# A change to a kernel

A Trainium2 kernel in raw Bass. Each change is traced through the code before it is run; then its result is given, and at the end why.

## The inputs

From the reference program:

~~~python
kernel_name = 'mk_prb_d1_jaxref_r8_ecc7ff'
_drawn_inputs = setup_inputs
def setup_inputs(seed: int=0):
    np.random.seed(seed)
    _w = jnp.asarray
    def _L0_attn_setup():
        import jax, jax.numpy as jnp
        import numpy as np
        D_MODEL = 256
        N_HEADS = 16
        N_KV = 4
        GROUP = N_HEADS // N_KV
        D_K = D_MODEL // N_HEADS
        D_V = D_MODEL // N_KV
        THETA = 10000.0
        Q_DIM = N_HEADS * D_K
        K_DIM = N_KV * D_K
        V_DIM = N_KV * D_V
        def _apply_rope(t, sin, cos):
            half = t.shape[-1] // 2
            x1, x2 = (t[..., :half], t[..., half:])
            rot = jnp.concatenate([-x2, x1], axis=-1)
            return t * cos + rot * sin
        key = jax.random.key(seed)
        k1, k2, k3 = jax.random.split(key, 3)
        x = jax.random.normal(k1, (2, 256, D_MODEL), dtype=jnp.float32)
        W_attn = jax.random.normal(k2, (D_MODEL, Q_DIM + K_DIM + V_DIM), dtype=jnp.float32) * 0.02
        W_out = jax.random.normal(k3, (N_HEADS * D_V, D_MODEL), dtype=jnp.float32) * 0.02
        b_out = jnp.zeros((D_MODEL,), dtype=jnp.float32)
        return {'x': x, 'W_attn': W_attn, 'W_out': W_out, 'b_out': b_out}
    _L0_attn_in = _L0_attn_setup()
    def _L0_ffn_setup():
        import jax, jax.numpy as jnp
        import numpy as np
        H, I, E, K = (256, 512, 8, 2)
        B, S = (1, 256)
        def _silu_mul(gu):
            d = gu.shape[-1] // 2
            return jax.nn.silu(gu[..., :d]) * gu[..., d:]
        key = jax.random.key(seed)
        ks = jax.random.split(key, 6)
        w_scale = 0.02
        return {'x': jax.random.normal(ks[0], (B, S, H), jnp.float32), 'gate_w': jax.random.normal(ks[1], (H, E), jnp.float32) * w_scale, 'base_gate_up': jax.random.normal(ks[2], (H, 2 * I), jnp.float32) * w_scale, 'base_down': jax.random.normal(ks[3], (I, H), jnp.float32) * w_scale, 'expert_gate_up': jax.random.normal(ks[4], (E, H, 2 * I), jnp.float32) * w_scale, 'expert_down': jax.random.normal(ks[5], (E, I, H), jnp.float32) * w_scale}
    _L0_ffn_in = _L0_ffn_setup()
    _d = {'L0_attn_x': _L0_attn_in['x'], 'L0_attn_W_attn': _L0_attn_in['W_attn'], 'L0_attn_W_out': _L0_attn_in['W_out'], 'L0_attn_b_out': _L0_attn_in['b_out'], 'L0_ffn_gate_w': _L0_ffn_in['gate_w'], 'L0_ffn_base_gate_up': _L0_ffn_in['base_gate_up'], 'L0_ffn_base_down': _L0_ffn_in['base_down'], 'L0_ffn_expert_gate_up': _L0_ffn_in['expert_gate_up'], 'L0_ffn_expert_down': _L0_ffn_in['expert_down']}
    _x0 = _d['L0_attn_x']
    _d['L0_attn_x'] = jax.random.normal(jax.random.fold_in(jax.random.key(seed), 1), (2, 1024, 256), dtype=_x0.dtype)
    del _x0
    return _d
def setup_inputs(seed=0):
    import zlib
    import numpy as np
    out = dict(_drawn_inputs(seed))
    spreads = {'L0_attn_b_out': (0.0, 0.789)}
    factors = {'L0_attn_W_attn': 8.0,
     'L0_attn_W_out': 8.0,
     'L0_ffn_gate_w': 3.873,
     'L0_ffn_expert_gate_up': 3.336,
     'L0_ffn_expert_down': 3.34,
     'L0_ffn_base_gate_up': 8.0,
     'L0_ffn_base_down': 8.0}
    for name, (base, spread) in spreads.items():
        noise = np.random.default_rng([zlib.crc32(name.encode()), seed]).standard_normal(out[name].shape)
        drawn = base * np.exp(spread * noise) if base else spread * noise
        out[name] = jnp.asarray(drawn.astype(out[name].dtype))
    for name, factor in factors.items():
        out[name] = (out[name] * factor).astype(out[name].dtype)
    return out
~~~

## The kernel

This version passes the check below. Parts that the changes do not touch are left out, as marked.

~~~python
from contextlib import ExitStack
import concourse.bass as bass
import concourse.mybir as mybir
P = 128
B, L, D = 2, 1024, 256
NH, NKV, DK, DV = 16, 4, 16, 64
E, I = 8, 512
TOK = B * L
NT = TOK // P
TB = L // P
KC = D // P
IC = I // P
NHK = NH + NKV
QK_COLS = NHK * DK
VG_COLS = NKV * DV + E
XTILES = 2 * NT + E - 1
NF = NT + XTILES
ROWS = NF * P
RING = 4
TAIL = 16
ST = 64
MCOL = 48
PAIRS = NH // 2
GROUPS = B * NKV
QH = 512
QT = QH // P
UNITS = GROUPS * 2 * (L // QH)
# ... lines 28 to 34 left out
def build(nc, x, w_attn, w_out, b_out, gate_w, base_gu, base_dn, exp_gu, exp_dn, consts, out):
    F32, F32R, I32 = mybir.dt.float32, mybir.dt.float32r, mybir.dt.int32
    ALU, ACT, AX = mybir.AluOpType, mybir.ActivationFunctionType, mybir.AxisListType
    ds = bass.ds
    ctx = ExitStack()
    with ctx:
        def sb(name, shape, dt=F32):
            return ctx.enter_context(nc.sbuf_tensor(name, shape, dt))
        def sb_both(name, shape):
            with nc.sbuf_tensor(name + "_r", shape, F32R) as as_r:
                pass
            return sb(name, shape), as_r
        def sem(name):
            return ctx.enter_context(nc.semaphore(name))
        xd = nc.dram_tensor("xd", (ROWS, D), F32, kind="Internal").ap()
        yd = nc.dram_tensor("yd", (ROWS, D), F32, kind="Internal").ap()
# ... lines 51 to 57 stand in the diff
        bias = sb("bias", [P, D])
        ident = cst[:, C_ID:C_ID + P]
        tri = cst[:, C_TRI:C_TRI + P]
        cosT = cst[:, C_COS:C_COS + TB * DK].rearrange("p (t d) -> p t d", d=DK)
        sinT = cst[:, C_SIN:C_SIN + TB * DK].rearrange("p (t d) -> p t d", d=DK)
        tie = cst[:, C_TIE:C_TIE + E * E].rearrange("p (e f) -> p e f", f=E)
        GU, DN = KC * 2 * I, IC * D
        WS = GU + DN
# ... lines 66 to 75 stand in the diff
        xs = mid[:, 0:NT * D].rearrange("p (t d) -> p t d", d=D)
        q_nat = mid[:, 0:4 * QT * P].rearrange("p (r t c) -> p r t c", r=4, t=QT)
        k_nat = mid[:, 2048:2048 + TB * 3 * ST].rearrange("p (t c) -> p t c", t=TB)
        v_nat = mid[:, 3584:3584 + 2 * TB * DV].rearrange("p (r t d) -> p r t d", r=2, t=TB)
        KT_raw, KT = sb_both("KT", [P, 2, 2, L])
        QT_raw, QTs = sb_both("QT", [P, 4, QH])
# ... lines 82 to 89 left out
        xT_hi = sb("xT_hi", [P, 2, D], F32R)
        xT_lo = sb("xT_lo", [P, 2, D], F32R)
        wrk, wrk_r = sb_both("wrk", [P, 2 * (NHK * ST + NKV * DV + 3 * QK_COLS)])
# ... lines 93 to 102 left out
        wo = wrk[:, 0:8 * D].rearrange("p (c d) -> p c d", c=8)
        fx = wrk[:, 2048:2048 + 2 * D].rearrange("p (r d) -> p r d", r=2)
        fy = wrk[:, 2560:2560 + 2 * D].rearrange("p (r d) -> p r d", r=2)
        fa = wrk[:, 3072:3072 + 2 * D].rearrange("p (r d) -> p r d", r=2)
        fb = wrk[:, 3584:3584 + 2 * D].rearrange("p (r d) -> p r d", r=2)
        xt_in = sb("xt_in", [P, 2, D])
        xT = sb("xT", [P, 2, D])
        stats = sb("stats", [P, NT, 6])
        mv = sb("mv", [P, NT, 2])
        veps = sb("veps", [P, NT])
# ... lines 113 to 121 stand in the diff
        best = sb("best", [P, 2, NT])
        wts = sb("wts", [P, 4, NT])
        cum = sb("cum", [P, 2, 8 + NT, E])
        cumt = sb("cumt", [P, 2, 4 + E])
        ntl = sb("ntl", [P, E])
# ... lines 127 to 132 stand in the diff
        eready = sb("eready", [P, XTILES], I32)
        efree = sb("efree", [P, E - RING], I32)
        ps_s = [ctx.enter_context(nc.psum_tensor(f"ps_s{i}", [P, 2 * 512], F32)) for i in range(2)]
# ... lines 136 to 138 left out
        s_cst, s_win, s_wbase, s_bias = sem("cst_in"), sem("w_in_in"), sem("w_base_in"), sem("bias_in")
        s_wexp = [sem(f"w_expert_in{i}") for i in range(E)]
        w_free, w_hi, w_split, b_hi, b_split = sem("w_place_free"), sem("w_high_parts"), sem("w_expert_split"), sem("w_base_high"), sem("w_base_split")
# ... lines 142 to 148 stand in the diff
        a_xtp, a_xt = sem("a_xT_in_psum"), sem("a_xT_ready")
        a_qk, a_vg = sem("a_qk_in_psum"), sem("a_vg_in_psum")
        a_vev = sem("a_v_evacuated")
        a_ra, a_rb = sem("a_rope_cos"), sem("a_rope_sin")
        a_ro, a_hi, a_lo = sem("a_roped"), sem("a_high_part"), sem("a_low_part")
        a_qst = [sem(f"a_qkv_stored{i}") for i in range(2)]
        r_ch, r_sel, r_cnt, r_d, r_e, r_pos = sem("r_chain"), sem("r_selected"), sem("r_counted"), sem("r_diff"), sem("r_exp"), sem("r_pos_ready")
        s_disp = sem("rows_dispatched")
        f_xl = [sem(f"f_x_loaded{i}") for i in range(2)]
        f_xtp, f_xt = sem("f_xT_in_psum"), sem("f_xT_ready")
        f_g, f_u, f_th, f_s, f_h = sem("f_gate_in_psum"), sem("f_up_in_psum"), sem("f_tanh"), sem("f_gate_silu"), sem("f_hidden")
        f_htp, f_ht, f_y, f_ye = sem("f_hT_in_psum"), sem("f_hT_ready"), sem("f_y_in_psum"), sem("f_y_evacuated")
        f_ys = [sem(f"f_y_stored{i}") for i in range(2)]
        t_q = [sem(f"t_q_loaded{i}") for i in range(4)]
        t_k, t_v = sem("t_k_loaded"), [sem(f"t_v_loaded{i}") for i in range(2)]
        t_kpad = sem("t_k_padding")
        t_misc, t_miscev = sem("t_misc_in_psum"), sem("t_misc_evacuated")
        t_p1, t_red, t_negm = sem("t_pass1_in_psum"), sem("t_pass1_reduced"), sem("t_negmax_ready")
        t_s, t_e, t_pv = sem("t_scores_in_psum"), sem("t_exp_done"), sem("t_pv_done")
        t_add, t_sum, t_cev = sem("t_probs_added"), sem("t_probs_summed"), sem("t_ctx_evacuated")
# ... lines 169 to 174 stand in the diff
        o_y = [sem(f"o_rows_picked{i}") for i in range(4)]
# ... lines 176 to 182 stand in the diff
            BODY += [(lu, n) for n in sorted(["T1", "T2", "DEN"] + k, key=lambda n: SLOT[n])]
        def misc_index(it, lu, name):
            if it is None:
                return PRO.index((lu, name)) if lu < 0 else len(PRO) + 4 * len(BODY)
            return it * len(BODY) + (len(PRO) + BODY.index((lu, name)))
        def before_unit(it, lu):
            if it is None:
# ... lines 190 to 192 left out
            return misc_index(it, lu - 1, "K3" if lu % 4 == 2 else "T2") + 1
        def misc_before(it, lu, m):
            return it * len(BODY) + (len(PRO) + len([n for l, n in BODY if l < lu or (l == lu and SLOT[n] <= 2 * m)]))
        FILL_BANK = [4, 5, 7, 4, 5, 4, 7, 5]
        FILL_AGO = [3, 2, 4, 3, 3, 2, 4, 3]
        def misc_of(lu, slot):
            return [n for l, n in BODY if l == lu and SLOT[n] == slot]
        def at(it, lu, per, plus=0):
            return per * lu + plus if it is None else it * (8 * per) + (per * lu + plus)
        YS_ALL = [16 + 16 * ((NF + 1 - h) // 2) for h in range(2)]
# ... lines 203 to 216 left out
        def _(sp):
            sp.dma_start(cst[:, :], consts).then_inc(s_cst, 16)
            xv = x.rearrange("b (t p) d -> p (b t) d", p=P)
            for j in range(4):
                sp.dma_start(xs[:, 4 * j:4 * j + 4, :], xv[:, 4 * j:4 * j + 4, :]).then_inc(s_x[j], 16)
            sp.dma_start(w_in[:, :, 0:QK_COLS + NKV * DV], w_attn.rearrange("(k p) n -> p k n", p=P)).then_inc(s_win, 16)
            sp.dma_start(w_in[:, :, QK_COLS + NKV * DV:], gate_w.rearrange("(k p) n -> p k n", p=P)).then_inc(s_win, 16)
            sp.dma_start(bias[:, :], b_out.partition_broadcast(P)).then_inc(s_bias, 16)
            for b in range(B):
                qb = qd[b * PAIRS * L:(b + 1) * PAIRS * L, :].rearrange("(c t) e -> t c e", c=PAIRS)
                kb = kd[b * NKV // 2 * L:(b + 1) * NKV // 2 * L, :].rearrange("(c t) e -> t c e", c=NKV // 2)
                vb = vd[b * NKV // 2 * L:(b + 1) * NKV // 2 * L, :].rearrange("(c t) e -> t c e", c=NKV // 2)
                with sp.Fori(0, TB // 2) as i:
                    for h in range(2):
# ... lines 231 to 233 left out
                        sp.dma_start(vb[ds(row, P), :, :], v_out[:, h, :].rearrange("p (c d) -> p c d", c=NKV // 2)).then_inc(a_qst[h], 16)
                        sp.wait_ge(a_lo, 2 * t + 2)
                        sp.dma_start(qb[ds(row, P), :, :], stack[:, h, 0:NH, :].rearrange("p (c e) k -> p c (e k)", c=PAIRS)).then_inc(a_qst[h], 16)
                        sp.dma_start(kb[ds(row, P), :, :], stack[:, h, NH:NHK, :].rearrange("p (c e) k -> p c (e k)", e=2)).then_inc(a_qst[h], 16)
            def load_base(n, h):
                sp.wait_ge(f_xtp, n - 1)
                sp.dma_start(xt_in[:, h:h + 1, :], xs[:, ds(n, 1), :]).then_inc(f_xl[h], 16)
            def load_x(n, h):
                sp.wait_ge(f_xtp, n - 1)
                k = n - NT
                split_by = sp.value_load(eready[0:1, k:k + 1] if isinstance(k, int) else eready[0:1, ds(k, 1)],
                                         min_val=1, max_val=E)
                sp.wait_ge(w_split, split_by)
                sp.dma_start(xt_in[:, h, :], xd[ds(n * P, P), :]).then_inc(f_xl[h], 16)
            def store_y(n, h):
                sp.wait_ge(f_ye, n + 1)
                sp.dma_start(yd[ds(n * P, P), :], y_sb[:, h, :]).then_inc(f_ys[h], 16)
# ... lines 251 to 267 left out
            def load_q(v, r):
                sp.dma_start(q_nat[:, r, :, :], qd[ds(v * QH, QH), :].rearrange("(t p) c -> p t c", p=P)).then_inc(t_q[r], 16)
            def load_k(it, g):
                sp.dma_start(k_nat[:, :, ST:2 * ST],
                             kd[ds(it * L + g // 2 * L, L), g % 2 * ST:(g % 2 + 1) * ST].rearrange("(t p) c -> p t c", p=P)).then_inc(t_k, 16)
            def load_v(it, g):
                sp.dma_start(v_nat[:, g % 2, :, :],
# ... lines 275 to 281 stand in the diff
            load_k(0, 0)
            load_v(0, 0)
            move_xy(NF - 2 - (NT + 18) - 1, NT + 18)
# ... lines 285 to 287 left out
            for h in range(2):
                sp.wait_ge(f_ys[h], YS_ALL[h])
# ... lines 290 to 292 left out
            with sp.Fori(0, UNITS // 8) as it:
                for lu in range(8):
                    sp.wait_ge(t_misc, before_unit(it, lu))
                    load_q(at(it, lu, 1, 4), lu % 4)
                    if lu % 4 == 0:
                        sp.wait_ge(t_pv, at(it, lu, 8, 8))
                        load_v(it, lu // 4 + 1)
                    if lu % 4 == 2:
# ... lines 301 to 307 stand in the diff
                half, q0 = divmod(tb, QT)
                if t == 0:
# ... lines 310 to 321 stand in the diff
                sp.dma_start(fx[:, t % 2, :], xo[t]).then_inc(o_in[t % 2], 16)
                sp.dma_start(fy[:, t % 2, :], yd[t * P:(t + 1) * P, :]).then_inc(o_in[t % 2], 16)
        @block.gpsimd
        def _(pool):
            nc.gpsimd.memset(zero[:, :], 0.0).then_inc(s_mem, 1)
# ... lines 327 to 335 left out
            for t in range(2):
                nc.gpsimd.tensor_scalar(xt_in[:, t, :], xs[:, t, :], 1.0, 0.0, ALU.mult, ALU.add).then_inc(a_xl, 1)
            for b in range(B):
                with pool.Fori(0, TB // 2 - b) as i:
                    for h in range(2):
                        t = i * 2 + (b * TB + h)
                        pool.wait_ge(a_xtp, t + 1)
                        pool.wait_ge(a_xn, t + 3)
                        nc.gpsimd.tensor_tensor(xt_in[:, h:h + 1, :], xs[:, ds(t + 2, 1), :], zero[:, :].unsqueeze(1), ALU.add).then_inc(a_xl, 1)
                        pool.wait_ge(a_hi, 2 * t + 2)
                        nc.gpsimd.tensor_tensor(stack[:, h, 0:NH, 2 * DK:3 * DK].bitcast(F32R), roped[:, h, 0:NH, :],
                                                stack[:, h, 0:NH, 0:DK], ALU.subtract).then_inc(a_lo, 1)
                        nc.gpsimd.tensor_tensor(stack[:, h, NH:, DK:2 * DK].bitcast(F32R), roped[:, h, NH:, :],
# ... lines 349 to 362 stand in the diff
                pool.wait_ge(s_wexp[e], 32)
                nc.gpsimd.tensor_scalar(hi, raw, 1.0, 0.0, ALU.mult, ALU.add).then_inc(w_hi, 1)
                pool.wait_ge(w_hi, e + 1)
# ... lines 366 to 372 stand in the diff
                    pool.indirect_dma_start(xd, bass.IndirectOffsetOnAxis(ap=pos[:, s, t:t + 1], axis=0),
                                            xs[:, t, :], None).then_inc(s_disp, 16)
            pool.wait_ge(r_tab, 3)
            for e in range(RING, E):
                tiles = pool.value_load(efree[0:1, e - RING:e - RING + 1], min_val=NT, max_val=NF)
                pool.wait_ge(f_y, tiles)
                nc.gpsimd.tensor_tensor(nought[:, :], nought[:, :], nought[:, :], ALU.add).then_inc(w_free, 1)
                pool.wait_ge(w_free, e - RING + 1)
                o = e % RING * 2 * WS + WS
                pool.dma_start(big[:, o:o + GU].rearrange("p (k n) -> p k n", k=KC),
                               exp_gu[e].rearrange("(k p) n -> p k n", p=P)).then_inc(s_wexp[e], 16)
                pool.dma_start(big[:, o + GU:o + WS].rearrange("p (k n) -> p k n", k=IC),
                               exp_dn[e].rearrange("(k p) n -> p k n", p=P)).then_inc(s_wexp[e], 16)
                split(e)
            pool.wait_ge(s_disp, 16 * 2 * NT)
            pool.wait_ge(f_xtp, NT)
# ... lines 389 to 397 stand in the diff
                    for a, (first, kt) in enumerate([(0, 1), (2, 3), (None, 4), (None, 5), (None, 6), (None, 7)]):
                        pool.wait_ge(t_e, at(it, lu, 8, kt + 3))
                        o = acc[:, u2, a % 2, :, :]
                        if first is None:
                            pool.wait_ge(t_add, at(it, lu, 6, 6 + a - 1))
                            nc.gpsimd.tensor_tensor(o, o, probs[:, kt, :, :], ALU.add).then_inc(t_add, 1)
                        else:
                            if a == 0:
                                if lu:
                                    pool.wait_ge(t_misc, misc_index(it, lu - 1, "DEN") + 1)
# ... lines 408 to 421 stand in the diff
                o = e * 2 * WS + WS
                act.dma_start(big[:, o:o + GU].rearrange("p (k n) -> p k n", k=KC),
                              exp_gu[e].rearrange("(k p) n -> p k n", p=P)).then_inc(s_wexp[e], 16)
                act.dma_start(big[:, o + GU:o + WS].rearrange("p (k n) -> p k n", k=IC),
                              exp_dn[e].rearrange("(k p) n -> p k n", p=P)).then_inc(s_wexp[e], 16)
            for h in range(2):
                act.sem_inc(a_qst[h], 16)
# ... lines 429 to 434 stand in the diff
            def std_of(q):
                act.wait_ge(s_veps, q + 1)
# ... lines 437 to 443 left out
            act.sem_inc(a_vg, 2)
            act.sem_inc(a_ro, 2)
            def a_xT_out(t, h):
                act.wait_ge(a_xtp, t + 1)
                act.wait_ge(a_vg, t + 1)
                nc.scalar.activation(xT[:, h, :], bank[5 * h][:, 0:D], ACT.Copy).then_inc(a_xt, 1)
            def a_out(t, h, stored):
                act.wait_ge(a_vg, t + 3)
                act.wait_ge(a_qst[h], stored)
                nc.scalar.activation(v_out[:, h, :], bank[3 + h][:, 0:NKV * DV], ACT.Copy)
                nc.scalar.activation(lg[:, ds(t, 1), :], bank[3 + h][:, NKV * DV:VG_COLS].unsqueeze(1), ACT.Copy).then_inc(a_vev, 1)
                act.wait_ge(a_ro, t + 3)
                nc.scalar.activation(stack[:, h, 0:NH, 0:2 * DK].rearrange("p h (c k) -> p h c k", c=2).bitcast(F32R),
                                     roped[:, h, 0:NH, :].unsqueeze(2).to_broadcast([P, NH, 2, DK]), ACT.Copy).then_inc(a_hi, 1)
                nc.scalar.activation(stack[:, h, NH:, 0:4 * DK].rearrange("p h (c k) -> p h c k", c=2)[:, :, :, 0:DK].bitcast(F32R),
                                     roped[:, h, NH:, :].unsqueeze(2).to_broadcast([P, NKV, 2, DK]), ACT.Copy).then_inc(a_hi, 1)
# ... lines 460 to 472 left out
                if q in (1, 2):
                    load_expert(q - 1)
# ... lines 475 to 486 stand in the diff
            def tanh(n, h):
                act.wait_ge(f_g, n + 1)
# ... lines 489 to 502 left out
            for n in range(1, 5):
# ... lines 504 to 507 left out
                k0, k1 = XTILES * (n - 1) // 4, XTILES * n // 4
                act.dma_start(xd[TOK + k0 * P:TOK + k1 * P, :].rearrange("(k p) d -> p k d", p=P),
# ... lines 510 to 515 stand in the diff
                    act_step(i * 2 + (n0 + h), 1 - h)
            def ev_misc(it, lu, name):
                act.wait_ge(t_misc, misc_index(it, lu, name) + 1)
                if name == "T1":
                    dst = QT1[:, (lu + 3) % 2, :]
# ... lines 521 to 527 stand in the diff
                    k = int(name[1])
                    dst = KT[:, g2, k // 2, (k % 2) * 512:(k % 2 + 1) * 512]
                nc.scalar.activation(dst, ps_misc, ACT.Copy).then_inc(t_miscev, 1)
# ... lines 531 to 545 left out
            with act.Fori(0, UNITS // 8) as it:
                for lu in range(8):
                    for m in range(4):
                        for name in misc_of(lu, 2 * m):
                            ev_misc(it, lu, name)
                        for kt in (2 * m, 2 * m + 1):
                            act.wait_ge(t_s, at(it, lu, 8, kt + 1))
                            act.wait_ge(t_pv, at(it, lu, 8, kt + 1))
                            act.wait_ge(t_add, at(it, lu, 6, ADDS[kt]))
                            nc.scalar.activation(probs[:, kt, :, :], ps_s[kt % 2][:, :].rearrange("p (h q) -> p h q", h=2),
# ... lines 556 to 570 stand in the diff
                act.wait_ge(o_done, t + 1)
                act.dma_start(ov[t], fb[:, t % 2, :]).then_inc(o_st[t % 2], 16)
            for h in range(2):
                act.wait_ge(o_st[h], 16 + 16 * (NT // 2))
        @block.vector
        def _(dve):
            def layer_norm(q):
# ... lines 578 to 580 left out
                for t in tiles:
                    nc.vector.bn_stats(stats[:, t, :], xs[:, t, :]).then_inc(s_bn, 1)
# ... lines 583 to 586 left out
                nc.vector.tensor_scalar(veps[:, four], mv[:, four, 1], EPS, None, ALU.add).then_inc(s_veps, 1)
# ... lines 588 to 590 left out
                for t in tiles:
                    nc.vector.tensor_scalar(xs[:, t, :], xs[:, t, :], mv[:, t, 0:1], rstd[:, t:t + 1],
                                            ALU.subtract, ALU.mult).then_inc(a_xn, 1)
# ... lines 594 to 596 left out
            for q in range(4):
                if q in (1, 2):
                    layer_norm(q + 1)
                with dve.Fori(0, 2) as i:
                    for h in range(2):
# ... lines 602 to 606 left out
                        cs = cosT[:, ds(tb, 1), :].to_broadcast([P, NHK, DK])
                        sn = sinT[:, ds(tb, 1), :].to_broadcast([P, NHK, DK])
                        nc.vector.tensor_tensor(rope_a[:, h, :, :], qk, cs, ALU.mult).then_inc(a_ra, 1)
                        nc.vector.tensor_tensor(rope_b[:, h, :, 0:H2], qk[:, :, H2:], sn[:, :, 0:H2], ALU.mult).then_inc(a_rb, 1)
                        nc.vector.tensor_tensor(rope_b[:, h, :, H2:], qk[:, :, 0:H2], sn[:, :, H2:], ALU.mult).then_inc(a_rb, 1)
# ... lines 612 to 614 left out
                        nc.vector.tensor_tensor(roped[:, h, :, :], rope_a[:, h, :, :], rope_b[:, h, :, :], ALU.add).then_inc(a_ro, 1)
# ... lines 616 to 619 left out
            def gate_silu(n, h):
                dve.wait_ge(f_th, n + 1)
                V.scalar_tensor_tensor(gate_s[:, h, :], gate_t[:, h, :], 1.0, bank[1 + 2 * h], ALU.add, ALU.mult).then_inc(f_s, 1)
            def gate_up(n, h):
                dve.wait_ge(f_s, n + 1)
                dve.wait_ge(f_u, n + 1)
                V.scalar_tensor_tensor(hid[:, h, :], gate_s[:, h, :], 0.5, bank[2 + 2 * h], ALU.mult, ALU.mult).then_inc(f_h, 1)
            def low_xT(n, h):
                dve.wait_ge(f_xt, n + 1)
                V.tensor_tensor(xT_lo[:, h, :], bank[0][:, 0:D], xT_hi[:, h, :].bitcast(F32), ALU.subtract).then_inc(f_xtl, 1)
# ... lines 630 to 632 left out
            def ev_y(n, h):
                dve.wait_ge(f_y, n + 1)
                V.tensor_copy(y_sb[:, h, :], bank[6][:, 0:D]).then_inc(f_ye, 1)
# ... lines 636 to 658 left out
            def route_select():
# ... lines 660 to 663 left out
                V.tensor_tensor(sel[:, 2, :, :], sel[:, 0, :, :], sel[:, 1, :, :], ALU.add).then_inc(r_sel, 1)
# ... lines 665 to 670 left out
            def route_counts():
# ... lines 672 to 674 left out
                src = 0
                for sh in (1, 2, 4, 8):
                    link(V.tensor_tensor(cum[:, 1 - src, 8:, :], cum[:, src, 8:, :], cum[:, src, 8 - sh:8 + NT - sh, :], ALU.add))
                    src = 1 - src
# ... lines 679 to 689 left out
            def route_experts():
                cm2 = r_eq[:, 0:XTILES * E].rearrange("p (k e) -> p k e", e=E)
                link(V.tensor_tensor(cm2, cumt[:, x_end, 4:].unsqueeze(1).to_broadcast([P, XTILES, E]),
                                     cst[:, C_TIX:C_TIX + XTILES].unsqueeze(2).to_broadcast([P, XTILES, E]), ALU.is_le))
                link(V.tensor_reduce(etf[:, :], cm2, AX.X, ALU.add))
                link(V.tensor_scalar(etf[:, :], etf[:, :], float(E - 1), None, ALU.min))
                eq = r_eq[:, 0:XTILES]
                link(V.tensor_scalar(eq, etf[:, :], float(RING), -float(RING), ALU.is_ge, ALU.mult))
                V.tensor_tensor(eslot[:, :], etf[:, :], eq, ALU.add).then_inc(r_tab, 1)
                V.tensor_scalar(eready[:, :], etf[:, :], 1.0, None, ALU.add).then_inc(r_tab, 1)
                V.tensor_scalar(efree[:, :], cumt[:, x_end, 4:4 + E - RING], float(NT), None, ALU.add).then_inc(r_tab, 1)
            def route_slots():
                link(V.tensor_tensor(ntl[:, :], cumt[:, x_end, 4:], ntl[:, :], ALU.subtract))
                link(V.tensor_scalar(ntl[:, :], ntl[:, :], float(P), float(TOK), ALU.mult, ALU.add))
                link(V.tensor_tensor(slotf[:, :, :], cum[:, c_end, 8:, :], tmp[:, :, :], ALU.subtract))
                link(V.tensor_tensor(slotf[:, :, :], slotf[:, :, :], pre, ALU.add))
                link(V.tensor_tensor(slotf[:, :, :], slotf[:, :, :], ntl[:, :].unsqueeze(1).to_broadcast([P, NT, E]), ALU.add))
            def route_positions():
                for s in range(2):
                    link(V.tensor_tensor(tmp[:, :, :], sel[:, s, :, :], slotf[:, :, :], ALU.mult))
                    link(V.tensor_reduce(posf[:, s, :], tmp[:, :, :], AX.X, ALU.add))
                    V.tensor_copy(pos[:, s, :], posf[:, s, :]).then_inc(r_pos, 1)
# ... lines 712 to 714 left out
            for n, part in enumerate(between):
# ... lines 716 to 720 left out
                if n:
                    dve.wait_ge(f_ys[(n - 1) % 2], (n - 1) // 2 * 16 + 16)
# ... lines 723 to 725 left out
            with dve.Fori(0, (NF - TAIL - n0) // 2) as i:
                for h in range(2):
# ... lines 728 to 732 left out
                    dve.wait_ge(f_ys[(n0 + h - 1) % 2], i * 16 + ((n0 + h - 1) // 2 * 16 + 16))
                    ev_y(n - 1, (n0 + h - 1) % 2)
            def reduce(it, lu, j):
                dve.wait_ge(t_p1, at(it, lu + 2, 16, j + 1))
                V.tensor_reduce(mpart[:, lu % 2, j:j + 1], ps_misc if it is None else bank[FILL_BANK[j % 8]], AX.X, ALU.max).then_inc(t_red, 1)
            def negmax(it, lu):
                dve.wait_ge(t_red, at(it, lu + 2, 16, 16))
                V.tensor_reduce(q_nat[:, (lu + 2) % 4, :, :].rearrange("p t (e c) -> p t e c", e=2)[:, :, :, MCOL].bitcast(F32R),
                                mpart[:, lu % 2, :].rearrange("p (t e k) -> p t e k", e=2, k=2),
                                AX.X, ALU.max, negate=True).then_inc(t_negm, 1)
            def invert(it, lu, c):
                if c == 0:
# ... lines 745 to 754 stand in the diff
                V.tensor_tensor(a[:, 0, :, :], a[:, 0, :, :], a[:, 1, :, :], ALU.add).then_inc(t_sum, 1)
            def dve_gap(n, gap):
                item, _ = gaps.get((n, gap), ((0, ""), None))
                if not isinstance(item[1], str):
                    reduce(None, *item)
                    if item[1] == 15:
                        negmax(None, item[0])
            for n in range(NF - TAIL, NF):
# ... lines 763 to 769 left out
                dve.wait_ge(f_ys[(n - 1) % 2], (n - 1) // 2 * 16 + 16)
                ev_y(n - 1, (n - 1) % 2)
                dve_gap(n, 2)
            low_hT(NF - 1, (NF - 1) % 2)
            dve.wait_ge(f_ys[(NF - 1) % 2], (NF - 1) // 2 * 16 + 16)
            ev_y(NF - 1, (NF - 1) % 2)
# ... lines 776 to 801 stand in the diff
                ins.then_inc(o_f, 1)
                dve.wait_ge(o_f, f[0])
            dve.wait_ge(s_bias, 16)
            for t in range(NT):
                h = t % 2
# ... lines 807 to 813 stand in the diff
                dve.wait_ge(o_st[h], 16 * (t // 2 + 1))
                V.tensor_tensor(fb[:, h, :], fa[:, h, :], bank[h][:, 0:D], ALU.add).then_inc(o_done, 1)
        @block.tensor
        def _(pe):
# ... lines 818 to 821 left out
            def a_xT_in(t, h):
                pe.wait_ge(a_xl, t + 1)
                for k in range(KC):
                    last = tr(bank[5 * h][:, k * P:(k + 1) * P], xt_in[:, h, k * P:(k + 1) * P], ident)
                last.then_inc(a_xtp, 1)
            def a_project(t, h):
                pe.wait_ge(a_xt, t + 1)
                pe.wait_ge(a_ro, t + 1)
                for k in range(KC):
                    last = mm(bank[1 + h][:, 0:QK_COLS], xT[:, h, k * P:(k + 1) * P], w_in[:, k, 0:QK_COLS],
                              start=k == 0, stop=k == KC - 1)
                last.then_inc(a_qk, 1)
                for k in range(KC):
                    last = mm(bank[3 + h][:, 0:VG_COLS], xT[:, h, k * P:(k + 1) * P], w_in[:, k, QK_COLS:],
# ... lines 836 to 849 left out
            def x_T(n, h, l):
                if l is None:
                    pe.wait_ge(a_xl, NT + n + 1)
# ... lines 853 to 857 left out
                for k in range(KC):
                    last = tr(bank[0][:, k * P:(k + 1) * P], xt_in[:, h, k * P:(k + 1) * P], ident)
# ... lines 860 to 940 left out
            def misc(it, lu, name):
                pe.wait_ge(t_miscev, misc_index(it, lu, name)) if not (it is None and (lu, name) == PRO[0]) else None
                if it is not None:
                    pe.wait_ge(t_red, at(it, lu + 2, 16, 4 * ((SLOT[name] + 1) // 2) - 1))
# ... lines 945 to 950 left out
                elif name == "T2":
                    v = lu + 1
                    pe.wait_ge(t_negm, at(it, v, 1, 1))
                    for j in range(QT):
                        last = tr(ps_misc[:, j * P:(j + 1) * P], q_nat[:, v % 4, j, :], ident)
                elif name == "DEN":
                    pe.wait_ge(t_sum, at(it, lu, 1, 1))
# ... lines 958 to 960 left out
                else:
# ... lines 962 to 965 left out
                    c0 = ST * (1 - var)
# ... lines 967 to 969 left out
            def fill(it, lu, j):
                qt, e, kc = j // 4, j // 2 % 2, j % 2
                if it is not None:
                    pe.wait_ge(t_red, at(it, lu + 2, 16, j - FILL_AGO[j % 8] + 1))
# ... lines 974 to 978 left out
                mm(ps_misc if it is None else bank[FILL_BANK[j % 8]], QT1[:, lu % 2, qt * P:(qt + 1) * P], KT[:, g2, e, kc * 512:(kc + 1) * 512],
                   start=True, stop=True).then_inc(t_p1, 1)
            def scores(it, lu, kt):
                pe.wait_ge(t_e, at(it, lu, 8, kt + 1))
# ... lines 983 to 989 left out
            def weighted(it, lu, kt, start, stop):
                g2 = lu // 4 % 2
                for e in range(2):
                    last = mm(ps_ctx[e * DV:(e + 1) * DV, :], v_nat[:, g2, kt, :], probs[:, kt, e, :], start=start, stop=stop)
                last.then_inc(t_pv, 1)
            def pe_gap(n, gap):
                item, before = gaps.get((n, gap), (None, None))
                if item is None:
                    return
                if before is not None and not isinstance(before[1], str):
                    pe.wait_ge(t_red, at(None, before[0] + 2, 16, before[1] + 1))
                elif before is not None:
# ... lines 1002 to 1012 left out
                e0, e1 = e1, e2
            h_T(NF - 1, (NF - 1) % 2)
# ... lines 1015 to 1021 stand in the diff
                for lu in range(8):
                    for m in range(4):
# ... lines 1024 to 1031 left out
                        if m == 0:
                            pe.wait_ge(t_e, at(it, lu, 8, 2))
                            weighted(it, lu - 1, 6, False, False)
                            weighted(it, lu - 1, 7, False, True)
                        else:
                            pe.wait_ge(t_e, at(it, lu, 8, 2 * m + 2))
                            if m == 1:
                                pe.wait_ge(t_cev, at(it, lu, 1, 1))
# ... lines 1040 to 1044 left out
            pe.wait_ge(t_e, 8 * UNITS + 2)
            weighted(None, UNITS - 1, 6, False, False)
            weighted(None, UNITS - 1, 7, False, True)
            pe.wait_ge(t_sum, UNITS + 1)
            pe.wait_ge(t_miscev, len(PRO) + 4 * len(BODY))
            pe.wait_ge(t_red, 16 * (UNITS + 2))
            for e in range(2):
                last = mm(ps_misc[e * DV:(e + 1) * DV, :], ones[:, 0:DV], acc[:, 1, 0, e, :], start=True, stop=True)
            last.then_inc(t_misc, 1)
            pe.wait_ge(o_w, 16)
            for t in range(NT):
# ... lines 1056 to 1059 left out
                for c in range(PAIRS):
                    last = mm(bank[h][:, 0:D], ct[:, t % 4, c, :], wo[:, c, :], start=c == 0, stop=c == PAIRS - 1)
                last.then_inc(o_mm, 1)
    return nc
def make_consts():
# ... lines 1065 to 1069 left out
    ang = np.arange(L, dtype=np.float32)[:, None] * inv[None, :]
# ... lines 1071 to 1091 left out
        args.append(nc.dram_tensor(name, a.shape, mybir.dt.from_np(a.dtype), kind="ExternalInput").ap())
# ... lines 1093 to 1098 left out
~~~

## The check

Each version is built for the chip and then run in the instruction-level simulator with its race detector on. The run must end, and the outputs must be finite and agree with the reference within bounds. A version can fail by a data race, a semaphore race, a deadlock, NaN or inf, wrong values, a read of memory that it has not written, or a refusal by the build. The simulator fills memory that was never written with NaN and refuses most reads of bytes that still belong to an earlier tile.

## Change 1, to the kernel above

~~~diff
--- before.py
+++ after.py
@@ -51,7 +51,7 @@
         qd = nc.dram_tensor("qd", ((GROUPS + 1) * 2 * L, P), F32, kind="Internal").ap()
         kd = nc.dram_tensor("kd", ((GROUPS // 2 + 1) * L, 2 * ST), F32, kind="Internal").ap()
         vd = nc.dram_tensor("vd", ((GROUPS // 2 + 1) * L, 2 * DV), F32, kind="Internal").ap()
-        cd = nc.dram_tensor("cd", ((UNITS + 1) * P, QH), F32, kind="Internal").ap()
+        cd = nc.dram_tensor("cd", ((UNITS + 2) * P, QH), F32, kind="Internal").ap()
         cst = sb("cst", [P, C_ALL])
         zero = sb("zero", [P, D])
         ones = sb("ones", [P, P])
@@ -66,10 +66,9 @@
         big, ring = sb_both("big", [P, RING * 2 * WS + WS])
         probs = big[:, 0:8 * 2 * QH].rearrange("p (k h q) -> p k h q", k=8, h=2)
         acc = big[:, 8192:12288].rearrange("p (u a h q) -> p u a h q", u=2, a=2, h=2)
-        ctx_raw = big[:, 12288:13312].rearrange("p (r q) -> p r q", r=2)
-        ctx_nrm = big[:, 13312:14336].rearrange("p (r q) -> p r q", r=2)
-        den = big[:, 14336:14848]
-        rden = big[:, 14848:15360]
+        ctx_nrm = big[:, 12288:13312].rearrange("p (r q) -> p r q", r=2)
+        y_stage = big[:, 13312:15360]
+        y_pick_rows = big[:, 15360:15360 + NT * 2 * D]
         y_pick = big[:, 15360:15360 + NT * 2 * D].rearrange("p (t s d) -> p t s d", t=NT, s=2)
         ct = big[:, 23552:27648].rearrange("p (r c q) -> p r c q", r=4, c=8)
         mid = sb("mid", [P, 4608])
@@ -113,9 +112,12 @@
         std = sb("std", [P, NT])
         rstd = sb("rstd", [P, NT])
         mpart = sb("mpart", [P, 2, QT * 2 * 2])
+        den = xT[:, :, :].rearrange("p r c -> p (r c)")
         lg = sb("lg", [P, NT, E])
         r_gt = sb("r_gt", [P, NT * E * E])
         r_eq = sb("r_eq", [P, NT * E * E])
+        rden = r_gt[:, 0:QH]
+        ctx_raw = r_eq[:, 0:2 * QH].rearrange("p (r q) -> p r q", r=2)
         rank = sb("rank", [P, NT, E])
         sel = sb("sel", [P, 3, NT, E])
         tmp = sb("tmp", [P, NT, E])
@@ -127,6 +129,7 @@
         slotf = sb("slotf", [P, NT, E])
         posf = sb("posf", [P, 2, NT])
         pos = sb("pos", [P, 2, NT], I32)
+        pos_now = sb("pos_now", [P, 8], I32)
         etf = sb("etf", [P, XTILES])
         nought = sb("nought", [P, 1])
         eslot = sb("eslot", [P, XTILES], I32)
@@ -142,7 +145,7 @@
         r_tab, f_xtl, f_htl = sem("r_tables_ready"), sem("f_xT_low_ready"), sem("f_hT_low_ready")
         s_x = [sem(f"x_in{i}") for i in range(4)]
         s_mem = sem("constants_set")
-        s_zero = sem("scratch_zeroed")
+        s_zero, s_tail = sem("slots_zeroed"), sem("tails_zeroed")
         s_bn, s_mv, s_veps, s_std, s_rstd = sem("bn_done"), sem("mv_done"), sem("veps_done"), sem("std_done"), sem("rstd_done")
         a_xn = sem("a_xn_ready")
         a_xl = sem("a_xn_tile")
@@ -169,6 +172,8 @@
         t_rd, t_nrm = sem("t_den_inverted"), sem("t_ctx_normalised")
         t_cst = [sem(f"t_ctx_stored{i}") for i in range(2)]
         t_set = sem("t_standin_set")
+        o_pick = sem("o_rows_in_place")
+        o_now = sem("o_slots_copied")
         o_w = sem("o_w_in")
         o_in = [sem(f"o_tile_in{i}") for i in range(2)]
         o_ct = [sem(f"o_ctx_in{i}") for i in range(4)]
@@ -176,7 +181,7 @@
         o_mm, o_f, o_done = sem("o_in_psum"), sem("o_chain"), sem("o_ready")
         o_st = [sem(f"o_stored{i}") for i in range(2)]
         PRO = [(-3, "T1"), (-3, "K0"), (-3, "K1"), (-3, "K2"), (-3, "K3"), (-2, "T1"), (-1, "T1"), (-1, "T2")]
-        SLOT = {"T1": 0, "K0": 1, "K2": 1, "DEN": 3, "T2": 5, "K1": 6, "K3": 6}
+        SLOT = {"T1": 0, "K0": 1, "K2": 1, "T2": 3, "DEN": 5, "K1": 6, "K3": 6}
         BODY = []
         for lu in range(8):
             k = {0: ["K0", "K1"], 1: ["K2", "K3"]}.get(lu % 4, [])
@@ -275,7 +280,7 @@
                              vd[ds(it * L + g // 2 * L, L), g % 2 * DV:(g % 2 + 1) * DV].rearrange("(t p) c -> p t c", p=P)).then_inc(t_v[g % 2], 16)
             for h in range(2):
                 sp.wait_ge(a_qst[h], 16 + 48 * (NT // 2))
-            sp.wait_ge(s_zero, 16 * 7)
+            sp.wait_ge(s_tail, 16 * 3)
             sp.wait_ge(f_xtp, NT)
             for v in range(4):
                 load_q(v, v)
@@ -301,7 +306,10 @@
                         sp.wait_ge(t_misc, misc_index(it, lu - 1, "K3") + 1)
                         load_k(it, lu // 4 + 2)
                     sp.wait_ge(t_nrm, at(it, lu, 1, 3))
-                    sp.dma_start(cd[ds(at(it, lu, 1) * P, P), :], ctx_nrm[:, (lu + 1) % 2, :]).then_inc(t_cst[(lu + 1) % 2], 16)
+                    sp.dma_start(cd[ds(at(it, lu, 1) * P, P), :], ctx_nrm[:, lu % 2, :]).then_inc(t_cst[lu % 2], 16)
+                for j in range(4):
+                    sp.wait_ge(o_y[j], it * 32 + 32)
+                sp.dma_start(y_pick_rows[:, ds(it * (8 * D), 8 * D)], y_stage).then_inc(o_pick, 16)
             xo = x.rearrange("b (t p) d -> (b t) p d", p=P)
             for t in range(NT):
                 b, tb = divmod(t, TB)
@@ -310,12 +318,14 @@
                     for h in range(2):
                         sp.wait_ge(t_cst[h], 16 + 16 * (UNITS // 2))
                 if t == TB:
-                    sp.wait_ge(t_nrm, UNITS + 3)
-                    sp.dma_start(cd[UNITS * P:(UNITS + 1) * P, :], ctx_nrm[:, 1, :]).then_inc(t_cst[1], 16)
-                    sp.wait_ge(t_cst[1], 16 + 16 * (UNITS // 2 + 1))
+                    for h in range(2):
+                        sp.wait_ge(t_nrm, UNITS + 3 + h)
+                        sp.dma_start(cd[(UNITS + h) * P:(UNITS + h + 1) * P, :], ctx_nrm[:, h, :]).then_inc(t_cst[h], 16)
+                    for h in range(2):
+                        sp.wait_ge(t_cst[h], 16 + 16 * (UNITS // 2 + 1))
                 if t >= 4:
                     sp.wait_ge(o_mm, t - 3)
-                src = cd[P * (1 + b * 16):P * (1 + (b + 1) * 16), :].rearrange("(c s p) q -> s p c q", s=2, p=P)
+                src = cd[P * (2 + b * 16):P * (2 + (b + 1) * 16), :].rearrange("(c s p) q -> s p c q", s=2, p=P)
                 sp.dma_start(ct[:, t % 4, :, :], src[half, :, :, q0 * P:(q0 + 1) * P]).then_inc(o_ct[t % 4], 16)
                 if t >= 2:
                     sp.wait_ge(o_done, t - 1)
@@ -349,14 +359,13 @@
                                                 stack[:, h, NH:, 0:DK], ALU.subtract).then_inc(a_lo, 1)
             for t in (NT - 2, NT - 1):
                 h = t % 2
+                pool.wait_ge(a_xtp, t + 1)
+                nc.gpsimd.tensor_scalar(xt_in[:, h, :], xs[:, h, :], 1.0, 0.0, ALU.mult, ALU.add).then_inc(a_xl, 1)
                 pool.wait_ge(a_hi, 2 * t + 2)
                 nc.gpsimd.tensor_tensor(stack[:, h, 0:NH, 2 * DK:3 * DK].bitcast(F32R), roped[:, h, 0:NH, :],
                                         stack[:, h, 0:NH, 0:DK], ALU.subtract).then_inc(a_lo, 1)
                 nc.gpsimd.tensor_tensor(stack[:, h, NH:, DK:2 * DK].bitcast(F32R), roped[:, h, NH:, :],
                                         stack[:, h, NH:, 0:DK], ALU.subtract).then_inc(a_lo, 1)
-            for t in range(2):
-                pool.wait_ge(a_xtp, NT - 1 + t)
-                nc.gpsimd.tensor_scalar(xt_in[:, t, :], xs[:, t, :], 1.0, 0.0, ALU.mult, ALU.add).then_inc(a_xl, 1)
             def split(e):
                 o = e % RING * 2 * WS
                 hi, lo, raw = ring[:, o:o + WS], ring[:, o + WS:o + 2 * WS], big[:, o + WS:o + 2 * WS]
@@ -366,7 +375,7 @@
                 nc.gpsimd.tensor_tensor(lo, raw, hi.bitcast(F32), ALU.subtract).then_inc(w_split, 1)
             for e in range(RING):
                 split(e)
-            pool.wait_ge(s_zero, 16 * 7)
+            pool.wait_ge(s_zero, 16 * 4)
             pool.wait_ge(r_pos, 2)
             for t in range(NT):
                 for s in range(2):
@@ -389,9 +398,14 @@
             nc.gpsimd.memset(k_nat[:, :, 0:ST], 0.0).then_inc(t_kpad, 1)
             nc.gpsimd.memset(k_nat[:, :, 2 * ST:], 0.0).then_inc(t_kpad, 1)
             nc.gpsimd.memset(v_nat[:, 1, :, :], 0.0).then_inc(t_set, 1)
+            nc.gpsimd.memset(den, 1.0).then_inc(t_set, 1)
+            nc.gpsimd.memset(rden, 1.0).then_inc(t_set, 1)
+            nc.gpsimd.memset(ctx_raw[:, 0, :], 1.0).then_inc(t_set, 1)
             pool.wait_ge(f_y, NF)
             nc.gpsimd.memset(acc[:, 1, :, :, :], 1.0).then_inc(t_set, 1)
             pool.sem_inc(t_add, 6)
+            for h in range(2):
+                pool.wait_ge(f_ys[h], YS_ALL[h])
             with pool.Fori(0, UNITS // 8) as it:
                 for lu in range(8):
                     u2 = lu % 2
@@ -408,14 +422,12 @@
                                 else:
                                     pool.wait_ge(t_misc, it * len(BODY) + len(PRO))
                             nc.gpsimd.tensor_tensor(o, probs[:, first, :, :], probs[:, kt, :, :], ALU.add).then_inc(t_add, 1)
-            for h in range(2):
-                pool.wait_ge(f_ys[h], YS_ALL[h])
-            for t in range(NT):
-                for s in range(2):
-                    pool.indirect_dma_start(y_pick[:, t, s, :], None, yd,
-                                            bass.IndirectOffsetOnAxis(ap=pos[:, s, t:t + 1], axis=0)).then_inc(o_y[t % 4], 16)
-                if t >= 3:
-                    pool.wait_ge(o_y[(t - 3) % 4], 32 * ((t - 3) // 4 + 1))
+                    nc.gpsimd.tensor_copy(pos_now[:, lu:lu + 1], pos[:, lu % 2, ds(it * 4 + lu // 2, 1)]).then_inc(o_now, 1)
+                    pool.wait_ge(o_now, at(it, lu, 1, 1))
+                    if lu == 0:
+                        pool.wait_ge(o_pick, it * 16 + 16)
+                    pool.indirect_dma_start(y_stage[:, lu * D:(lu + 1) * D], None, yd,
+                                            bass.IndirectOffsetOnAxis(ap=pos_now[:, lu:lu + 1], axis=0)).then_inc(o_y[lu // 2], 16)
         @block.scalar
         def _(act):
             def load_expert(e):
@@ -429,6 +441,7 @@
                 act.sem_inc(f_ys[h], 16)
                 act.sem_inc(t_cst[h], 16)
                 act.sem_inc(o_st[h], 16)
+            act.sem_inc(o_pick, 16)
             act.sem_inc(t_e, 2)
             act.sem_inc(t_pv, 5)
             act.sem_inc(t_nrm, 2)
@@ -475,12 +488,6 @@
             a_xT_out(NT - 1, 1)
             a_out(NT - 2, 0, 16 + 48 * (NT // 2 - 1))
             a_out(NT - 1, 1, 16 + 48 * (NT // 2 - 1))
-            act.dma_start(qd[GROUPS * 2 * L:, :].rearrange("(k p) d -> p k d", p=P),
-                          zero[:, 0:P].unsqueeze(1).to_broadcast([P, 2 * L // P, P])).then_inc(s_zero, 16)
-            act.dma_start(kd[GROUPS // 2 * L:, :].rearrange("(k p) d -> p k d", p=P),
-                          zero[:, 0:2 * ST].unsqueeze(1).to_broadcast([P, L // P, 2 * ST])).then_inc(s_zero, 16)
-            act.dma_start(vd[GROUPS // 2 * L:, :].rearrange("(k p) d -> p k d", p=P),
-                          zero[:, 0:2 * DV].unsqueeze(1).to_broadcast([P, L // P, 2 * DV])).then_inc(s_zero, 16)
             def ev_xT(n, h):
                 act.wait_ge(f_xtp, n + 1)
                 nc.scalar.activation(xT_hi[:, h, :], bank[0][:, 0:D], ACT.Copy).then_inc(f_xt, 1)
@@ -510,6 +517,12 @@
                               zero[:, :].unsqueeze(1).to_broadcast([P, k1 - k0, D])).then_inc(s_zero, 16)
                 if n > 2:
                     load_expert(n - 1)
+            act.dma_start(qd[GROUPS * 2 * L:, :].rearrange("(k p) d -> p k d", p=P),
+                          zero[:, 0:P].unsqueeze(1).to_broadcast([P, 2 * L // P, P])).then_inc(s_tail, 16)
+            act.dma_start(kd[GROUPS // 2 * L:, :].rearrange("(k p) d -> p k d", p=P),
+                          zero[:, 0:2 * ST].unsqueeze(1).to_broadcast([P, L // P, 2 * ST])).then_inc(s_tail, 16)
+            act.dma_start(vd[GROUPS // 2 * L:, :].rearrange("(k p) d -> p k d", p=P),
+                          zero[:, 0:2 * DV].unsqueeze(1).to_broadcast([P, L // P, 2 * DV])).then_inc(s_tail, 16)
             n0 = 5
             with act.Fori(0, (NF - TAIL - n0) // 2) as i:
                 for h in range(2):
@@ -521,7 +534,7 @@
                 elif name == "T2":
                     dst = QT2[:, (lu + 1) % 2, :]
                 elif name == "DEN":
-                    act.wait_ge(t_nrm, at(it, lu, 1, 2))
+                    act.wait_ge(t_rd, at(it, lu, 4, 2))
                     dst = den
                 else:
                     g2 = 0 if lu < 0 else (lu // 4 + 1) % 2
@@ -556,15 +569,15 @@
                                                  ACT.Exp, scale=SCALE).then_inc(t_e, 1)
                         if m == 0:
                             act.wait_ge(t_pv, at(it, lu, 8, 8))
-                            act.wait_ge(t_nrm, at(it, lu, 1, 1))
+                            act.wait_ge(t_nrm, at(it, lu, 1, 2))
                             nc.scalar.activation(ctx_raw[:, (lu + 1) % 2, :], ps_ctx, ACT.Copy).then_inc(t_cev, 1)
                         for name in misc_of(lu, 2 * m + 1):
                             ev_misc(it, lu, name)
             act.wait_ge(t_pv, 8 * UNITS + 8)
-            act.wait_ge(t_nrm, UNITS + 1)
+            act.wait_ge(t_nrm, UNITS + 2)
             nc.scalar.activation(ctx_raw[:, 1, :], ps_ctx, ACT.Copy).then_inc(t_cev, 1)
             act.wait_ge(t_misc, len(PRO) + 4 * len(BODY) + 1)
-            act.wait_ge(t_nrm, UNITS + 2)
+            act.wait_ge(t_rd, 4 * UNITS + 2)
             nc.scalar.activation(den, ps_misc, ACT.Copy).then_inc(t_miscev, 1)
             ov = out.rearrange("b (t p) d -> (b t) p d", p=P)
             for t in range(NT):
@@ -745,10 +758,10 @@
                     dve.wait_ge(t_miscev, misc_index(it, lu, "DEN") + 1)
                 V.reciprocal(rden[:, c * P:(c + 1) * P], den[:, c * P:(c + 1) * P]).then_inc(t_rd, 1)
             def normalise(it, lu):
-                dve.wait_ge(t_rd, at(it, lu, 4, 4))
-                dve.wait_ge(t_cev, at(it, lu, 1, 1))
-                dve.wait_ge(t_cst[(lu + 1) % 2], 16 * (lu // 2) + 16 if it is None else it * 64 + (16 * (lu // 2) + 16))
-                V.tensor_tensor(ctx_nrm[:, (lu + 1) % 2, :], ctx_raw[:, (lu + 1) % 2, :], rden, ALU.mult).then_inc(t_nrm, 1)
+                dve.wait_ge(t_rd, at(it, lu, 4, 2))
+                dve.wait_ge(t_cev, min(lu, UNITS) + 1 if it is None else at(it, lu, 1, 1))
+                dve.wait_ge(t_cst[lu % 2], 16 * (lu // 2) + 16 if it is None else it * 64 + (16 * (lu // 2) + 16))
+                V.tensor_tensor(ctx_nrm[:, lu % 2, :], ctx_raw[:, lu % 2, :], rden, ALU.mult).then_inc(t_nrm, 1)
             def total(it, lu):
                 dve.wait_ge(t_add, at(it, lu, 6, 6))
                 a = acc[:, (lu - 1) % 2, :, :, :]
@@ -776,26 +789,32 @@
             dve.wait_ge(w_split, E)
             V.memset(probs[:, 6, :, :], 1.0).then_inc(t_set, 1)
             V.memset(probs[:, 7, :, :], 1.0).then_inc(t_set, 1)
-            dve.wait_ge(t_set, 4)
+            dve.wait_ge(t_set, 7)
             with dve.Fori(0, UNITS // 8) as it:
                 for lu in range(8):
                     for m in range(4):
                         for j in range(4 * m, 4 * m + 4):
                             reduce(it, lu, j)
                         if m == 0:
+                            invert(it, lu, 2)
+                            invert(it, lu, 3)
+                        if m == 1:
                             total(it, lu)
                         if m == 2:
+                            normalise(it, lu)
+                        if m == 3:
+                            negmax(it, lu)
                             invert(it, lu, 0)
                             invert(it, lu, 1)
-                        if m == 3:
-                            negmax(it, lu)
-                            invert(it, lu, 2)
-                            invert(it, lu, 3)
-                            normalise(it, lu)
-            total(None, UNITS)
-            for c in range(4):
-                invert(None, UNITS, c)
-            normalise(None, UNITS)
+            for lu in (UNITS, UNITS + 1):
+                invert(None, lu, 2)
+                invert(None, lu, 3)
+                if lu == UNITS:
+                    total(None, lu)
+                normalise(None, lu)
+                if lu == UNITS:
+                    invert(None, lu, 0)
+                    invert(None, lu, 1)
             f = [0]
             def olink(ins):
                 f[0] += 1
@@ -807,7 +826,7 @@
                 dve.wait_ge(o_in[h], 32 * (t // 2 + 1))
                 olink(V.tensor_tensor(fa[:, h, :], fx[:, h, :], fy[:, h, :], ALU.add))
                 olink(V.tensor_tensor(fa[:, h, :], fa[:, h, :], bias[:, :], ALU.add))
-                dve.wait_ge(o_y[t % 4], 32 * (t // 4 + 1))
+                dve.wait_ge(o_pick, 16 + 16 * (UNITS // 8))
                 olink(V.scalar_tensor_tensor(fa[:, h, :], y_pick[:, t, 0, :], wts[:, 2, t:t + 1], fa[:, h, :], ALU.mult, ALU.add))
                 olink(V.scalar_tensor_tensor(fa[:, h, :], y_pick[:, t, 1, :], wts[:, 3, t:t + 1], fa[:, h, :], ALU.mult, ALU.add))
                 dve.wait_ge(o_mm, t + 1)
@@ -1015,7 +1034,7 @@
             pe.wait_ge(f_ye, NF - 1)
             down(NF - 1, (NF - 1) % 2, e0)
             pe.wait_ge(f_ye, NF)
-            pe.wait_ge(t_set, 4)
+            pe.wait_ge(t_set, 7)
             pe.wait_ge(t_red, 32)
             weighted(None, -1, 7, True, False)
             with pe.Fori(0, UNITS // 8) as it:
~~~

### Trace

1. Hunks in order.
- `cd` grows to `UNITS + 2` rows of P. In `big`, `ctx_nrm` moves to 12288, `y_stage` takes 13312:15360, and `y_pick_rows` names the bytes of `y_pick`.
- `den` moves onto `xT`, `rden` onto `r_gt[:, 0:512]`, `ctx_raw` onto `r_eq[:, 0:1024]`. `pos_now` is new.
- New semaphores: `s_tail`, `o_pick`, `o_now`. `SLOT` exchanges T2 and DEN (3 and 5).
- SP: waits on `s_tail`, stores `ctx_nrm[lu % 2]`, copies `y_stage` to `y_pick_rows` once per trip, makes two tail stores, shifts `src` by one row.
- Pool: `xt_in` copies move earlier, `s_zero` wait is 64, three memsets are added, and gathers move into the loop.
- ACT: pre-increments `o_pick`, moves the tail zeroing, changes the waits for `den` and `ctx_raw`.
- DVE: normalisation is one unit later, inverts are split over two units, `t_set` is 7, and the final wait is on `o_pick`. PE: `t_set` is 7.

2. Sizes. UNITS = 8·2·2 = 32, so the loops have 4 trips. `y_stage` is 8·256 = 2048 columns, exactly 13312 to 15360. `y_pick_rows` is 8192 columns and trip 3 writes 6144:8192. `xT` has 512 columns for `den`; `r_gt` and `r_eq` have 16·64 = 1024 columns each. `pos_now` costs 32 bytes per partition.

3. Does each gathered row land where `y_pick` reads it? At (it, lu) the slot is `pos[:, lu % 2, it * 4 + lu // 2]`, and the row goes to column (8it+lu)·256 after SP's copy. `y_pick[:, t, s]` is at (2t+s)·256 with t = 4it + lu//2 and s = lu%2, which is the same column. The int32 copy on Pool is exact for these small indices.

4. Zeroing counts. The loop `for n in range(1, 5)` gives four DMAs on `s_zero`, total 64, and the three moved DMAs give `s_tail` 48. Both waits ask for the full sum, so no partial DMA completion can satisfy them.

5. Pool's moved copies. For t = 14 the wait is `a_xtp` 15, and for t = 15 it is 16, the same values as before. Could Pool then block `a_lo` for tile 14 in a cycle? PE's `a_xT_in` needs only `a_xl`, already 16 after the loop, and `a_project(14)` needs `a_ro` 15, which with the pre-increment of 2 means tile 12. No cycle appears.

6. Who owns the aliased bytes? Pool memsets `den`, `rden` and `ctx_raw[0]` after `f_xtp` NT and `r_tab` 3. `f_xtp` NT follows every `a_project` on PE, and the Trainium skill's TensorE page states that matmuls complete in program order, so `xT` is free. `r_tab` 3 comes after the last printed uses of `r_eq`. The remaining routing uses of `r_gt` are in left-out lines.

7. `t_set`: Pool gives `v_nat`, `den`, `rden`, `ctx_raw`, `acc` = 5, and DVE gives 2. Both waits of 7 need all of them. `ctx_raw[1]` has no memset, but ACT writes it at lu 0 before `normalise(0, 1)` reads it.

8. Inverts, first trips. At lu 0, m 0, chunks 2 and 3 bring `t_rd` to 2; `normalise` waits 2; at m 3 chunks 0 and 1 bring it to 4. At lu 1, m 0, it reaches 6 and `normalise` waits 4+2 = 6. ACT's `den` write at lu waits 4lu+2, so the old chunks 2 and 3 have been read. DEN(lu) carries the sum of unit lu-1, used by `normalise(lu+1)`, which reads raw slot (lu+1)%2, the evacuation of unit lu-1. Numerator and denominator match.

9. `ctx_raw` reuse. The evacuation at lu writes slot (lu+1)%2 and waits `t_nrm` lu+2, meaning `normalise(lu-1)`, the last reader, is complete. `normalise(lu)` waits `t_cev` lu+1, stronger than required. It runs at m 2 and that evacuation at m 0, so no circular wait arises.

10. `ctx_nrm` and `cd`. Unit u lands in row u+2, matching `P * (2 + b * 16)`. `normalise(32)` and `(33)` wait `t_cst` 272, the pre-increment plus 16 stores. The tail stores wait `t_nrm` 35 and 36, then `t_cst` 288 on both. Batch 0 needs rows 2 to 17 only, stored inside the loop.

11. Tail. Chunks 2 and 3 at lu 32 bring `t_rd` to 130, `total` gives `t_sum` 33, and PE makes the last DEN. ACT's final evacuation waits `t_nrm` 34, given by `normalise(31)`, then `den` waits 130. `normalise(32)` needs `t_cev` 33; chunks 0 and 1 wait the last `t_miscev`; chunks 2 and 3 bring 134, which `normalise(33)` waits for. It ends.

12. Slots. T2 at slot 3 waits `t_red` 7 in its unit and DEN at slot 5 waits 11, following the same rule by slot; DVE's `total` at m 1 precedes the reduces of m 2. T2 needs `negmax(lu-1)`, issued in the previous unit. ACT's `QT2` write comes after a `t_s` wait of unit lu, so PE has finished unit lu-1's scores, the old reader. `before_unit` still names the last misc it needs: T2, or K3 at slot 6.

13. Gather handshake. SP waits each `o_y` at 32it+32, two full DMAs. Pool at lu 0 waits `o_pick` 16it+16, so `y_stage` is not overwritten before the copy, and no later DMA shares `o_y` with a pending wait. Pool at unit 7 needs nothing SP issues after that wait: the q loads run four units ahead. No deadlock.

14. Is `pos_now[:, 0:1]` safe? At it 1, lu 0 the `tensor_copy` into it stands before `pool.wait_ge(o_pick, ...)`, while the gather of it 0, lu 0 used it for offsets. No printed semaphore tells Pool that this gather finished. The later columns are covered by that wait. The skill's DMA page says Pool's own Q7 cores compute SWDGE descriptors, so the offsets are consumed on the issuing engine, eight units earlier on the same queue. The Trainium skill does not say when the offset read counts as ended, so a data race remains possible here.

15. The final reads of `y_pick` wait `o_pick` 80 = 16 + 4·16, all copies. Gathers of `yd` follow both `YS_ALL` waits, and `y_stage` bytes are free after `f_y` NF.

16. Weighing. All counts, rows and slots close. The riskiest new access is the rewrite of `pos_now[:, 0:1]`, which rests on the descriptors having been generated on Pool's queue before it; for `y_stage`, `pool.wait_ge(o_pick, it * 16 + 16)` closes the reuse. A pass is the likelier forecast, with a data race on `pos_now` as the main alternative.

Verdict before the run: it passes the check (chance of passing: 66 in 100).

### Result

The version failed with a data race.

~~~text
RaceCondition: Single-core race (core 0)
WRITE(pos_now) without proper synchronization with prior op READ(pos_now) that updates o_rows_picked0 to 16, but this WRITE only waited on o_rows_picked0 >= 0.
Prior Instruction I-1115 :  PL DMACopy out=[dt.float32@big_set+13312:[[27648, 128], [1, 256]]] in=[dt.float32@yd_set:[[256, 7040], [1, 256]], dt.int32@pos_now_set:[[8, 128], [1, 1]], R[Pool_last_index_1113]] queue=qPoolDynamic mode=Copy oob_is_err=True cce_op=AluOpType.bypass single_packet=False ant_dge_precooked=False  update:S[o_rows_picked0]+=16
Current Instruction I-1096 :  PL TensorCopy out=[dt.int32@pos_now_set:[[8, 128], [1, 1]]] in=[dt.int32@pos_set:R[Pool_tmp_1101][[32, 128], [1, 1]]]  update:S[o_slots_copied]++1
~~~

## Trying a fix

Step 14: the READ is trip 0's unit-0 gather, adding 16 to `o_rows_picked0`; the WRITE is trip 1's `tensor_copy` to `pos_now[:, 0:1]`, counting 0 of them. Queue order gives no cover. The wait on `o_pick`, which implies that gather's completion, must precede the copy.

~~~diff
--- before.py
+++ after.py
@@ -423,8 +423,8 @@
                                     pool.wait_ge(t_misc, it * len(BODY) + len(PRO))
                             nc.gpsimd.tensor_tensor(o, probs[:, first, :, :], probs[:, kt, :, :], ALU.add).then_inc(t_add, 1)
+                    if lu == 0:
+                        pool.wait_ge(o_pick, it * 16 + 16)
                     nc.gpsimd.tensor_copy(pos_now[:, lu:lu + 1], pos[:, lu % 2, ds(it * 4 + lu // 2, 1)]).then_inc(o_now, 1)
                     pool.wait_ge(o_now, at(it, lu, 1, 1))
-                    if lu == 0:
-                        pool.wait_ge(o_pick, it * 16 + 16)
                     pool.indirect_dma_start(y_stage[:, lu * D:(lu + 1) * D], None, yd,
                                             bass.IndirectOffsetOnAxis(ap=pos_now[:, lu:lu + 1], axis=0)).then_inc(o_y[lu // 2], 16)
~~~

SP issues trip it's copy only after all four `o_y` reach 32it+32, so Pool's wait for `o_pick` at 16(it+1)+16 orders all eight gathers before any column of `pos_now` is rewritten. Trip 0 passes on ACT's pre-increment. No count changes, and SP's copy needs nothing from Pool's next trip, so no cycle appears. What remains is a second fault in later trips or the rearranged tail, which the first stop may have hidden. Chance of passing: 83 in 100.

The patched version failed with a data race.

~~~text
RaceCondition: Single-core race (core 0)
WRITE(r_gt) without proper synchronization with prior op READ(r_gt) which is DVE instruction #1220, but this WRITE is only synchronized with DVE instructions through #1219.
Prior Instruction I-4301 : DVE TensorTensor wait:S[t_ctx_stored0]>=272 out=[dt.float32@big_set+12288:[[27648, 128], [1, 512]]] in=[dt.float32@r_eq_set:[[1024, 128], [1, 512]], dt.float32@r_gt_set:[[1024, 128], [1, 512]]] op=AluOpType.mult  update:S[t_ctx_normalised]++1
Current Instruction I-4303 : DVE Reciprocal wait:S[t_misc_evacuated]>=137 out=[dt.float32@r_gt_set:[[1024, 128], [1, 128]]] in=[dt.float32@xT_set:[[512, 128], [1, 128]]]  update:S[t_den_inverted]++1
~~~

### A second try, on top of the first

The first fault is gone; the run now stops at another, in DVE's tail. `normalise(None, UNITS)`, DVE #1220, reads all of `rden`, which lies on `r_gt`, and adds to `t_nrm`. `invert(None, UNITS, 0)` then rewrites columns 0:128. Its wait of 137 on `t_miscev` (8 + 4·32 + 1) covers the last `den` write, which ACT makes after `t_rd` 130, so it proves DVE only through #1219. Change 1's tail put chunks 0 and 1 directly behind the normalisation. In the loop, four reduces and `negmax`, which waits for their `t_red`, stand between. The tail needs its own completion wait: `t_nrm` at 2 + 33 = `UNITS + 3`, before the inverts. One wait also covers chunk 1 and the next pass's chunks 2 and 3.

~~~diff
--- before.py
+++ after.py
@@ -814,4 +814,5 @@
                 normalise(None, lu)
                 if lu == UNITS:
+                    dve.wait_ge(t_nrm, UNITS + 3)
                     invert(None, lu, 0)
                     invert(None, lu, 1)
~~~

ACT gives `t_nrm` 2 and the loop 32, so `normalise(None, UNITS)` brings it to 35, exactly the new wait, and every later rewrite of `rden` follows its completion. That multiply waits only for `t_rd` 130, `t_cev` 33 and stores already issued, so no cycle forms. The next increment, to 36, comes after this wait on DVE. The first run past this point still has the tail stores and output projection to clear; their counts of 36, 288 and 80 close. Chance of passing: 86 in 100.

The patched version passed the check.

The patched version passed, but was not run on a chip. It cures both ordering gaps. Try 2 misplaces "proves DVE only through #1219": `t_rd` 130 reaches `invert(None, UNITS, 3)`, #1218. It is `total`, through `t_sum` 33 and the last DEN, that gives #1219. ACT's last `den` write could carry the `t_nrm` wait instead.

## Why change 1 failed

An indirect DMA's offset read stays open until its completion semaphore. The DMA page gives that semaphore as the order an author has, and the `o_now` wait counts copies, never gathers. Before the change the gathers read `pos` directly, and nothing rewrote it, so no wait was needed.

The second rule is the checker's: a DVE rewrite of bytes that an earlier DVE instruction read needs a wait or an explicit drain that implies the read completed. Before the change, ACT's `den` write waited for the previous `normalise` through `t_nrm`, so `t_miscev` carried that order to `invert`. The change replaced that wait by one on `t_rd`. In the loop `negmax` restored the order; in the tail nothing did.

Harm on a chip from the `pos_now` race is unclear (not run). The DMA page says Q7 cores compute the descriptors. The later `o_now` waits need every core past seven more copies, which likely puts descriptor generation earlier.

The trace in hindsight. Step 14 reached the exact pair and noted that the `o_pick` wait came after the write. It then leaned on the offsets being consumed "on the issuing engine, eight units earlier on the same queue", which is not a completion. The printed waits placed before the write, on `t_e`, `t_add`, `t_misc` and the `o_now` of earlier units, are on semaphores that no gather increments.

Step 16 turned this open race into a 66 percent pass, although the lines issue that rewrite with no covering wait on every schedule. Step 13 closed `y_stage` correctly, since its wait stands before the next gather. The same test applied to `pos_now` would have given a forecast of a data race.

The trace also never checked the reuse of `rden`. Steps 8, 9 and 11 count `t_rd`, `t_cev` and `t_nrm`, but name no wait that proves `normalise` complete before the rewrite of chunk 0. The second run showed that the tail needed one. The figures that the tail rests on hold: `t_rd` 130 and 134, `t_nrm` 35 and 36, `t_cst` 272 and 288, and `o_pick` 80.

To carry over. When an indirect DMA in a loop reads its offsets from a small buffer that is rewritten each trip, check that a wait implying that DMA's completion stands before the rewrite, and not merely before the next DMA. When a change replaces a wait, look for every other order that the old one carried, in the loop and again in its tail.
